# A change to a kernel

A Trainium2 kernel in raw Bass. Each change is traced through the code before it is run; then its result is given, and at the end why.

## The inputs

The reference program's inputs, by name, type and shape:

~~~text
x: float32 [8, 256, 128]
ctx_1024: float32 [8, 512, 128]
mask_BxSxS2_bf0: bool [8, 256, 512]
g_xattn: float32 [1]
g_ffn: float32 [1]
L0_xattn_W_Q: float32 [128, 128]
L0_xattn_W_K: float32 [128, 128]
L0_xattn_W_V: float32 [128, 128]
L0_xattn_W_O: float32 [128, 128]
L0_ffn_Wg: float32 [128, 8]
L0_ffn_W1: float32 [8, 128, 256]
L0_ffn_b1: float32 [8, 256]
L0_ffn_W2: float32 [8, 256, 128]
L0_ffn_b2: float32 [8, 128]
~~~

## The kernel

This version passes the check below. Parts that the changes do not touch are left out, as marked.

~~~python
from contextlib import ExitStack
import concourse.bass as bass
from concourse import mybir
F32 = mybir.dt.float32
BF16 = mybir.dt.bfloat16
U8 = mybir.dt.uint8
U32 = mybir.dt.uint32
I32 = mybir.dt.int32
ALU = mybir.AluOpType
ACT = mybir.ActivationFunctionType
AX_X = mybir.AxisListType.X
P = 128
B = 8
S = 256
S2 = 512
D = 128
H = 16
DK = D // H
QT = S // P
KC = S2 // P
PAIRS = H // 2
E = 8
HC = 2
VW = 32
UNITS = 2 * PAIRS
GROUPS = 4
# ... lines 27 to 46 stand in the diff
        self.n = 2 * r + off
        self.turn = r + off // 2
        self.par = off % 2
        self.first = isinstance(self.n, int) and self.n == 0
# ... lines 51 to 53 left out
def count(batch, per, k):
    return per * batch.n + k
def hold(engine, semaphore, value):
    engine.wait_ge(semaphore, value)
    engine.nop(nofuse=True)
# ... lines 59 to 70 left out
def build(nc, x, ctxT, mask, gates, wqT, wkT, wvT, woT, wg, w1, b1, w2, b2, eye, out):
    with ExitStack() as stack:
        def sb(name, shape, dt):
            return stack.enter_context(nc.sbuf_tensor(name, shape, dt))
# ... lines 75 to 80 left out
        maskb = [sb(f"maskb{p}", [P, QT, S2], BF16) for p in range(2)]
        k_stack = [sb(f"k_stack{p}", [P, PAIRS, S2], BF16) for p in range(2)]
        q_stack = [sb(f"q_stack{p}", [P, PAIRS, S], BF16) for p in range(2)]
        v_sb = [sb(f"v_sb{p}", [P, KC, H, VW], F32) for p in range(2)]
        k_parts = sb("k_parts", [P, 3, S2], BF16)
        q_parts = sb("q_parts", [P, 3, S], BF16)
        k_rest = sb("k_rest", [P, S2], F32)
        q_rest = sb("q_rest", [P, S], F32)
        probs = sb("probs", [P, 2, 4, 2, 2 * S], F32)
        eye_f = sb("eye_f", [P, P], F32)
        eye_b = sb("eye_b", [P, P], BF16)
# ... lines 92 to 96 left out
        w1_sb = sb("w1_sb", [P, E, HC * P], F32)
        w2_sb = sb("w2_sb", [P, E, HC, D], F32)
# ... lines 99 to 101 left out
        gate_t = sb("gate_t", [P, 2], F32)
# ... lines 103 to 111 left out
        xn2T = [sb(f"xn2T{p}", [P, S], F32) for p in range(2)]
        row_max = sb("row_max", [P, QT, 2, PAIRS], F32)
# ... lines 114 to 116 left out
        att_sb = sb("att_sb", [P, 2, S], F32)
        den = sb("den", [P, 16], F32)
        rden = sb("rden", [P, 16], F32)
# ... lines 120 to 126 stand in the diff
        expert_sum = sb("expert_sum", [P, QT], F32)
        expert_inv = sb("expert_inv", [P, QT], F32)
        expert_p = sb("expert_p", [P, QT, E], F32)
        top_p = sb("top_p", [P, QT, 8], F32)
        top_i = sb("top_i", [P, QT, 8], U32)
        top_f = sb("top_f", [P, QT, 2], F32)
# ... lines 133 to 139 stand in the diff
        any_flag = sb("any_flag", [1, 1], I32)
        bank = [stack.enter_context(nc.psum_tensor(f"bank{i}", [P, 512], F32)) for i in range(4, 8)]
# ... lines 142 to 149 stand in the diff
        w_in = sem("w_in")
        mask_in = sem("mask_in")
# ... lines 152 to 155 left out
        q_scratch_out = sem("q_scratch_out")
        k_scratch_out = sem("k_scratch_out")
        stack_in = [[sem(f"stack_in{p}_{half}") for half in range(2)] for p in range(2)]
        neg_max_in = [[sem(f"neg_max_in{p}_{half}") for half in range(2)] for p in range(2)]
        out_done = sem("out_done")
        stack_ones = sem("stack_ones")
        v_filled = sem("v_filled")
        numbers_set = sem("numbers_set")
        eye_b_set = sem("eye_b_set")
        half_set = sem("half_set")
# ... lines 166 to 174 left out
        xnT_ready = sem("xnT_ready")
        q_mm = sem("q_mm")
        k_mm = sem("k_mm")
        v_mm = sem("v_mm")
        q1_ready = sem("q1_ready")
        q_rest_ready = sem("q_rest_ready")
        q_low_ready = sem("q_low_ready")
        k1_ready = sem("k1_ready")
        k_rest_ready = sem("k_rest_ready")
        k_low_ready = sem("k_low_ready")
        v_ready = sem("v_ready")
        maskb_ready = sem("maskb_ready")
        mx_mm = sem("mx_mm")
        mx_read = sem("mx_read")
        neg_max_step = sem("neg_max_step")
        neg_max_mm = sem("neg_max_mm")
        neg_maxT_ready = sem("neg_maxT_ready")
        st_mm = sem("st_mm")
        probs_ready = sem("probs_ready")
        av_mm = sem("av_mm")
        att_ready = sem("att_ready")
        attT_mm = sem("attT_mm")
        den_step = sem("den_step")
        att_n_ready = sem("att_n_ready")
        att_nT_mm = sem("att_nT_mm")
        att_nT_ready = sem("att_nT_ready")
        proj_mm = sem("proj_mm")
        x2_ready = sem("x2_ready")
# ... lines 203 to 206 left out
        xn2T_ready = sem("xn2T_ready")
        logits_mm = sem("logits_mm")
        logits_step = sem("logits_step")
        logits_read = sem("logits_read")
        expert_e_ready = sem("expert_e_ready")
        route_step = sem("route_step")
        route_ready = sem("route_ready")
        routeT_mm = sem("routeT_mm")
        routeT_ready = sem("routeT_ready")
        b2_mm = sem("b2_mm")
        acc_set = sem("acc_set")
        h_mm = sem("h_mm")
        h_ready = sem("h_ready")
        y_mm = sem("y_mm")
        acc_step = sem("acc_step")
        out_ready = sem("out_ready")
        block = stack.enter_context(nc.Block())
        @block.sync
        def _(sp):
# ... lines 226 to 232 left out
            def load_mask(n):
                if not n.early:
                    hold(sp, maskb_ready, count(n, 1, -1))
                sp.dma_start(mask_sb[n.par][:, :, :], mask_tiles[:, n.tiles(), :]).then_inc(batch_mask_in[n.par], 16)
            sp.dma_start(x_all[:, 0:QT, :], x_tiles[:, 0:QT, :]).then_inc(x_in, 16)
            for dst, src in ((eye_f, eye), (wq_sb, wqT), (wk_sb, wkT), (wv_sb, wvT)):
                sp.dma_start(dst[:, :], src).then_inc(w_in, 16)
# ... lines 240 to 268 stand in the diff
                    hold(sp, neg_max_in[a.par][half], 16 * MAX_DMAS * a.turn)
                sp.dma_start(max_scratch[a.par, half], neg_maxT[:, :]).then_inc(max_scratch_out, 16)
                hold(sp, max_scratch_out, count(a, 32, 16 * (half + 1)))
                rows = max_scratch[a.par, half].rearrange("(m j i) n -> j m i n", j=2, i=HALF)
                for j in range(2):
                    r0 = 64 * j + QK_ROWS
# ... lines 275 to 297 left out
            for dst, src in ((wo_sb[:, :], woT), (wg_sb[:, :], wg), (w1_sb[:, :, :], w1), (b1_sb[:, :, :], b1),
                             (w2_sb[:, :, :, :], w2), (b2_sb[:, :], b2)):
                sp.dma_start(dst, src).then_inc(ffn_in, 16)
            later_steps(sp, step)
            sp.wait_ge(out_done, 16 * B)
# ... lines 303 to 323 stand in the diff
            def rstd(n, step_sem, dst, ready):
                hold(gp, step_sem, count(n, 5, 5))
                gp.tensor_tensor(dst[:, :], var_eps[:, :], minus_half[:, :], ALU.pow).then_inc(ready, 1)
            def mask_bias(a):
                if not a.early:
                    gp.wait_ge(st_mm, count(a, 2 * UNITS, -2 * UNITS))
                hold(gp, batch_mask_in[a.par], 16 * (a.turn + 1))
                gp.tensor_scalar(maskb[a.par][:, :, :], mask_sb[a.par][:, :, :], MASKED, 1.0, ALU.mult, ALU.mult
                                 ).then_inc(maskb_ready, 1)
# ... lines 333 to 338 stand in the diff
                    low_parts(p, q_parts, q_rest, q_rest_ready, q_low_ready, q_scratch_out)
                if c:
# ... lines 341 to 383 stand in the diff
                if v == 0:
# ... lines 385 to 405 stand in the diff
                for t in range(QT):
                    mm = pe.transpose(out_t[0:M_ROWS * 2 * HALF, t * P:(t + 1) * P],
                                      neg_max_parts[:, t, :, :].rearrange("p m h -> p (m h)"), eye_b[:, :])
                mm.then_inc(neg_max_mm, 1)
            def scores(b, u, masked):
# ... lines 411 to 417 stand in the diff
                        r0, ch = 64 * j, 2 * half + cc
                        rows = QK_ROWS + M_ROWS
                        mm = pe.matmul(st_bank[:, j, cc * S:(cc + 1) * S],
                                       k_stack[b.par][r0:r0 + rows, i, ch * P:(ch + 1) * P],
                                       q_stack[b.par][r0:r0 + rows, i, :], start=True, stop=True, skip_group_check=masked)
                        if masked:
                            for t in range(QT):
                                mm = pe.matmul(st_bank[:, j, cc * S + t * P:cc * S + (t + 1) * P],
                                               maskb[b.par][:, t, ch * P:(ch + 1) * P], eye_b[:, :],
# ... lines 427 to 457 stand in the diff
                        mm = pe.transpose(misc[:, k * P:(k + 1) * P], att_sb[:, gl, t * P:(t + 1) * P], eye_f[:, :])
                mm.then_inc(attT_mm, 1)
# ... lines 460 to 483 stand in the diff
            def gate(c):
                pe.wait_ge(xn2T_ready, count(c, 1, 1))
                for t in range(QT):
# ... lines 487 to 498 stand in the diff
                for t in range(QT):
# ... lines 500 to 570 stand in the diff
            pe.wait_ge(k_rest_ready, 1)
            pe.transpose(misc[0:1, 0:P], any_col[:, :], eye_f[:, :]).then_inc(any_mm, 1)
# ... lines 573 to 579 left out
        def _(act):
            act.wait_ge(ffn_in, 16)
            act.activation(gate_t[:, :], gates_sb[:, :], ACT.Tanh).then_inc(gates_set, 1)
            def copy_xnT(a):
                act.wait_ge(xnT_mm, count(a, 1, 1))
                act.copy(xnT[:, :], misc[:, 0:S]).then_inc(xnT_ready, 1)
# ... lines 586 to 592 stand in the diff
                if a.first:
                    act.wait_ge(v_filled, 4)
                if not a.early:
                    act.wait_ge(av_mm, count(a, 4, -4))
                act.copy(v_sb[a.par][:, :, :, 0:DK].rearrange("p c h d -> p (c h) d"),
                         misc[:, :].rearrange("p (c d) -> p c d", d=DK)).then_inc(v_ready, 1)
# ... lines 599 to 606 left out
            def copy_heads(b, hh):
                act.wait_ge(av_mm, count(b, 4, 2 * hh + 2))
                if not (b.first and hh == 0):
                    act.wait_ge(attT_mm, count(b, 2, hh))
                act.copy(att_sb[:, :, :].rearrange("p g s -> p (g s)"), av_bank[:, :]).then_inc(att_ready, 1)
# ... lines 612 to 614 left out
            def copy_x2T(c):
                act.wait_ge(xn2T_mm, count(c, 1, 1))
                act.copy(xn2T[c.par][:, :], misc[:, 0:S]).then_inc(xn2T_ready, 1)
            def route_exp(c):
                act.wait_ge(logits_read, count(c, 1, 1))
                act.activation(expert_e[:, :, :], logit_d[:, :, :], ACT.Exp).then_inc(expert_e_ready, 1)
            def copy_routeT(c):
                act.wait_ge(routeT_mm, count(c, 1, 1))
# ... lines 623 to 667 stand in the diff
        @block.vector
        def _(dve):
# ... lines 670 to 686 left out
            def rest(a, high, parts, dst, width, low, ready):
                dve.wait_ge(high, count(a, 1, 1))
# ... lines 689 to 698 stand in the diff
                dve.tensor_scalar(neg_max[:, :, :, :], row_max[:, :, :, pairs], LOWEST, -1.0, ALU.max, ALU.mult
                                  ).then_inc(neg_max_step, 1)
                dve.wait_ge(neg_max_step, count(a, 6, 3 * half + 1))
                if not (a.first and half == 0):
                    dve.wait_ge(neg_max_mm, count(a, 2, half))
                src = neg_max[:, :, :, :].rearrange("p t j i -> p t (j i)")
                dve.tensor_copy(neg_max_parts[:, :, 0, :], src).then_inc(neg_max_step, 1)
                dve.wait_ge(neg_max_step, count(a, 6, 3 * half + 2))
                dve.tensor_tensor(neg_max_parts[:, :, 1, :], src, neg_max_parts[:, :, 0, :], ALU.subtract
                                  ).then_inc(neg_max_step, 1)
            def copy_maxT(n, half):
                dve.wait_ge(neg_max_mm, count(n, 2, half + 1))
                if not (n.first and half == 0):
                    dve.wait_ge(max_scratch_out, count(n, 32, 16 * half))
                dve.tensor_copy(neg_maxT[:, :], misc[:, :].bitcast(BF16)[0:M_ROWS * 2 * HALF, 0:S]
                                ).then_inc(neg_maxT_ready, 1)
            def normalise(b, hh):
                dve.wait_ge(attT_mm, count(b, 2, hh + 1))
                heads = misc[:, :].rearrange("p (k w) -> p k w", w=VW)
                dve.tensor_scalar(den[:, :], heads[:, :, DK], 1e-30, None, ALU.max).then_inc(den_step, 1)
                dve.wait_ge(den_step, count(b, 4, 2 * hh + 1))
                dve.reciprocal(rden[:, :], den[:, :]).then_inc(den_step, 1)
                dve.wait_ge(den_step, count(b, 4, 2 * hh + 2))
                if hh == 0 and not b.first:
                    dve.wait_ge(att_nT_mm, count(b, 1, 0))
                half = H // 2
                dve.tensor_tensor(
                    att_n[:, :, hh * 64:(hh + 1) * 64].rearrange("p t (h d) -> p t h d", d=DK),
                    misc[:, :].rearrange("p (t h w) -> p t h w", t=QT, h=half)[:, :, :, 0:DK],
                    rden[:, :].rearrange("p (t h) -> p t h", t=QT).unsqueeze(3).to_broadcast([P, QT, half, DK]),
                    ALU.mult).then_inc(att_n_ready, 1)
# ... lines 730 to 745 left out
            def route(c):
# ... lines 747 to 763 left out
                link(dve.tensor_copy(top_f[:, :, :], top_i[:, :, 0:2]))
                for m in range(2):
# ... lines 766 to 778 stand in the diff
                        dve.wait_ge(acc_set, count(c, 1, 1))
                        dve.wait_ge(route_ready, count(c, 1, 1))
                    else:
# ... lines 782 to 830 stand in the diff
            first_step(step)
            dve.wait_ge(mask_in, 16)
            dve.tensor_reduce(any_col[:, :], mask_all[:, :, :].rearrange("p t k -> p (t k)").bitcast(I32), AX_X, ALU.max
# ... lines 834 to 839 left out
            dve.wait_ge(numbers_set, 1)
            later_steps(dve, step)
def kernel(x, ctx_1024, mask_BxSxS2_bf0, g_xattn, g_ffn, L0_xattn_W_Q, L0_xattn_W_K, L0_xattn_W_V, L0_xattn_W_O,
           L0_ffn_Wg, L0_ffn_W1, L0_ffn_b1, L0_ffn_W2, L0_ffn_b2):
    import numpy as np
# ... lines 845 to 851 stand in the diff
        "mask": np.asarray(mask_BxSxS2_bf0),
        "gates": np.ascontiguousarray(np.broadcast_to(
            np.concatenate([np.asarray(g_xattn), np.asarray(g_ffn)])[None, :], (P, 2))),
# ... lines 855 to 872 left out
~~~

## The check

Each version is built for the chip and then run in the instruction-level simulator with its race detector on. The run must end, and the outputs must be finite and agree with the reference within bounds. A version can fail by a data race, a semaphore race, a deadlock, NaN or inf, wrong values, a read of memory that it has not written, or a refusal by the build. The simulator fills memory that was never written with NaN and refuses most reads of bytes that still belong to an earlier tile.

## Change 1, to the kernel above

~~~diff
--- before.py
+++ after.py
@@ -27,20 +27,23 @@
 SCALE = 1.0 / float(DK) ** 0.5
 EPS = 1e-5
 MASKED = -1e30
+TWO_ONES = 1.0 + 0x3F80 * 2.0 ** -23
 LOWEST = -1e29
-K_PARTS = [0, 0, 0, 1, 1, 2]
-Q_PARTS = [0, 1, 2, 0, 1, 0]
-TERMS = len(K_PARTS)
+Q_RUNS = [(0, 3, 1), (0, 2, 1), (0, 1, 1)]
+K_RUNS = [(0, 1, 3), (1, 1, 2), (2, 1, 1)]
+TERMS = 6
 QK_ROWS = TERMS * DK
 M_ROWS = 2
-STACK_DMAS = 2 * (TERMS + TERMS)
+SCRATCH_DMAS = 2 * len(Q_RUNS)
+STACK_DMAS = 2 * 2
 MAX_DMAS = 2
 HALF = PAIRS // 2
 MX_UNITS = [(i, qt) for i in range(PAIRS) for qt in range(QT)]
-HIDDEN_SLOTS = {9: 0, 11: 1, 13: 2, 15: 3, 1: 4, 3: 5, 5: 6, 7: 7}
-OUT_SLOTS = {13: 0, 1: 1, 5: 2, 8: 3}
-ADD_SLOTS = {14: 0, 2: 1, 6: 2, 9: 3}
-OUT_NEXT = 10
+HIDDEN_SLOTS = {11 + 2 * x: x for x in range(3)}
+LATER_HIDDEN_SLOTS = {2 * x - 5: x for x in range(3, E)}
+OUT_SLOTS = {14: 0}
+LATER_OUT_SLOTS = {2 * x - 2: x for x in range(1, E)}
+ADD_SLOTS = {4 * p + 1: p for p in range(E // 2)}
 ROUTE_STEPS = 9
 class Batch:
     def __init__(self, r, off):
@@ -120,7 +123,7 @@
         att_n = sb("att_n", [P, QT, D], F32)
         att_nT = sb("att_nT", [P, S], F32)
         h_sb = sb("h_sb", [P, 4, HC, S], F32)
-        acc = sb("acc", [P, QT, D], F32)
+        acc = [sb(f"acc{p}", [P, QT, D], F32) for p in range(2)]
         logit_top = sb("logit_top", [P, QT, 8], F32)
         logit_d = sb("logit_d", [P, QT, E], F32)
         expert_e = sb("expert_e", [P, QT, E], F32)
@@ -133,7 +136,7 @@
         is_top = sb("is_top", [P, 2, QT, E], F32)
         chosen = sb("chosen", [P, QT, E], F32)
         expert_no = sb("expert_no", [P, QT, E], F32)
-        route_w = sb("route_w", [P, QT, E], F32)
+        route_w = [sb(f"route_w{p}", [P, QT, E], F32) for p in range(2)]
         route_wT = sb("route_wT", [E, S], F32)
         any_col = sb("any_col", [P, 1], F32)
         any_row = sb("any_row", [1, 1], F32)
@@ -142,8 +145,8 @@
         st_bank = stack.enter_context(nc.psum_tensor("st_bank", [P, 2, 512], F32))
         mx_bank = stack.enter_context(nc.psum_tensor("mx_bank", [P, 2, 512], F32))
         av_bank, h_bank, y_bank, misc = bank
-        k_scratch = nc.dram_tensor("k_scratch", [2, 3, P, S2], BF16, kind="Internal").ap()
-        q_scratch = nc.dram_tensor("q_scratch", [2, 3, P, S], BF16, kind="Internal").ap()
+        k_scratch = nc.dram_tensor("k_scratch", [2, 2, TERMS * DK, PAIRS, S2], BF16, kind="Internal").ap()
+        q_scratch = nc.dram_tensor("q_scratch", [2, 2, TERMS * DK, PAIRS, S], BF16, kind="Internal").ap()
         max_scratch = nc.dram_tensor("max_scratch", [2, 2, M_ROWS * 2 * HALF, S], BF16, kind="Internal").ap()
         x_in = sem("x_in")
         x_rest_in = sem("x_rest_in")
@@ -240,29 +243,35 @@
             sp.dma_start(mask_all[:, :, :], mask_tiles).then_inc(mask_in, 16)
             sp.dma_start(gates_sb[:, :], gates).then_inc(ffn_in, 16)
             sp.dma_start(x_all[:, QT:, :], x_tiles[:, QT:, :]).then_inc(x_rest_in, 16)
-            jobs = ((q_parts, q_scratch, q_stack, Q_PARTS, q1_ready, q_low_ready, q_scratch_out),
-                    (k_parts, k_scratch, k_stack, K_PARTS, k1_ready, k_low_ready, k_scratch_out))
+            jobs = ((q_parts, q_scratch, q_stack, Q_RUNS, q1_ready, q_low_ready, q_scratch_out),
+                    (k_parts, k_scratch, k_stack, K_RUNS, k1_ready, k_low_ready, k_scratch_out))
             def write_scratch(p):
-                for parts, scratch, _, _, high, low, written in jobs:
+                for parts, scratch, _, runs, high, low, written in jobs:
                     hold(sp, high, count(p, 1, 1))
                     hold(sp, low, count(p, 2, 2))
                     if not p.early:
                         hold(sp, stack_in[p.par][1], 16 * STACK_DMAS * p.turn)
-                    sp.dma_start(scratch[p.par].rearrange("t p n -> p t n"), parts[:, :, :]).then_inc(written, 16)
+                    for j in range(2):
+                        t0 = 0
+                        for part, n, copies in runs:
+                            src = parts[64 * j:64 * j + 64, part:part + n, :]
+                            if copies > 1:
+                                src = src.to_broadcast([64, copies, parts.shape[2]])
+                            t1 = t0 + n * copies
+                            dst = scratch[p.par, j, t0 * DK:t1 * DK].rearrange("(t d) i n -> (d i) t n", d=DK)
+                            sp.dma_start(dst, src).then_inc(written, 16)
+                            t0 = t1
             def read_stacks(p, half):
                 if p.early:
                     sp.wait_ge(stack_ones, 2)
                 else:
                     hold(sp, st_mm, count(p, 2 * UNITS, -4 * UNITS + UNITS * (half + 1)))
-                for _, scratch, rows, order, _, _, written in jobs:
-                    hold(sp, written, count(p, 16, 16))
-                    pairs = slice(half * HALF, (half + 1) * HALF)
+                pairs = slice(half * HALF, (half + 1) * HALF)
+                for _, scratch, rows, _, _, _, written in jobs:
+                    hold(sp, written, count(p, 16 * SCRATCH_DMAS, 16 * SCRATCH_DMAS))
                     for j in range(2):
-                        for t, part in enumerate(order):
-                            c0 = 64 * j + DK * HALF * half
-                            src = scratch[p.par, part, c0:c0 + DK * HALF, :].rearrange("(i d) n -> d i n", d=DK)
-                            r0 = 64 * j + DK * t
-                            sp.dma_start(rows[p.par][r0:r0 + DK, pairs, :], src).then_inc(stack_in[p.par][half], 16)
+                        sp.dma_start(rows[p.par][64 * j:64 * j + QK_ROWS, pairs, :], scratch[p.par, j, :, pairs, :]
+                                     ).then_inc(stack_in[p.par][half], 16)
             def max_rows(a, half):
                 hold(sp, neg_maxT_ready, count(a, 2, half + 1))
                 if not a.early:
@@ -303,21 +312,19 @@
         @block.gpsimd
         def _(gp):
             gp.memset(minus_half[:, :], -0.5).then_inc(half_set, 1)
-            for p in range(2):
-                gp.memset(k_stack[p][:, :, :], 1.0).then_inc(stack_ones, 1)
-            gp.iota(expert_no[:, :, :], pattern=[[0, QT], [1, E]], base=0, channel_multiplier=0,
-                    allow_small_or_imprecise_dtypes=True).then_inc(numbers_set, 1)
-            for p in range(2):
-                gp.memset(v_sb[p][:, :, :, :], 0.0).then_inc(v_filled, 1)
-            gp.wait_ge(v_filled, 2)
-            for p in range(2):
-                gp.memset(v_sb[p][:, :, :, DK:DK + 1], 1.0).then_inc(v_filled, 1)
-            gp.wait_ge(w_in, 64)
-            gp.tensor_copy(eye_b[:, :], eye_f[:, :]).then_inc(eye_b_set, 1)
+            gp.wait_ge(half_set, 1)
+            def constants():
+                for p in range(2):
+                    gp.memset(k_stack[p][:, :, :].rearrange("p i n -> p (i n)").bitcast(F32), TWO_ONES
+                              ).then_inc(stack_ones, 1)
+                gp.wait_ge(w_in, 64)
+                gp.tensor_copy(eye_b[:, :], eye_f[:, :]).then_inc(eye_b_set, 1)
+                gp.iota(expert_no[:, :, :], pattern=[[0, QT], [1, E]], base=0, channel_multiplier=0,
+                        allow_small_or_imprecise_dtypes=True).then_inc(numbers_set, 1)
             def low_parts(a, parts, rest, rest_ready, low_ready, written):
                 gp.wait_ge(rest_ready, count(a, 1, 1))
                 if not a.first:
-                    hold(gp, written, count(a, 16, 0))
+                    hold(gp, written, count(a, 16 * SCRATCH_DMAS, 0))
                 gp.tensor_scalar(parts[:, 1, :], rest[:, :], 1.0, 1.0, ALU.mult, ALU.mult).then_inc(low_ready, 1)
                 gp.wait_ge(low_ready, count(a, 2, 1))
                 gp.tensor_tensor(parts[:, 2, :], rest[:, :], parts[:, 1, :], ALU.subtract).then_inc(low_ready, 1)
@@ -333,6 +340,8 @@
             def step(p, a, b, c, d):
                 if p:
                     rstd(p, ln1_step, rstd1, rstd1_ready)
+                if not a and not c:
+                    constants()
                 if a:
                     mask_bias(a)
                 if p:
@@ -341,43 +350,38 @@
                     rstd(c, ln2_step, rstd2, rstd2_ready)
                 if p:
                     low_parts(p, k_parts, k_rest, k_rest_ready, k_low_ready, k_scratch_out)
-            gp.wait_ge(half_set, 1)
             first_step(step)
             later_steps(gp, step)
         @block.tensor
         def _(pe):
-            def transpose_x(p, a, b, c):
+            def transpose_x(p, b):
                 pe.wait_ge(xn_ready, count(p, 1, 1))
                 if p.first:
                     pe.wait_ge(w_in, 64)
-                elif c:
-                    pe.wait_ge(att_n_ready, count(c, 2, 2))
-                elif b:
+                if b:
                     pe.wait_ge(neg_maxT_ready, count(b, 2, 2))
                 for t in range(QT):
                     mm = pe.transpose(misc[:, t * P:(t + 1) * P], xn[:, t, :], eye_f[:, :])
                 mm.then_inc(xnT_mm, 1)
-            def project_q(p, c):
+            def project_q(p):
                 pe.wait_ge(xnT_ready, count(p, 1, 1))
-                if c:
-                    pe.wait_ge(att_nT_ready, count(c, 1, 1))
                 pe.matmul(misc[:, 0:S], wq_sb[:, :], xnT[:, :], start=True, stop=True).then_inc(q_mm, 1)
             def project_k(p, c):
                 pe.wait_ge(ctx_in[p.par], 16 * (p.turn + 1))
                 pe.wait_ge(q_rest_ready, count(p, 1, 1))
                 if c:
-                    pe.wait_ge(x2_ready, count(c, 1, 1))
+                    pe.wait_ge(att_n_ready, count(c, 2, 2))
                 pe.matmul(misc[:, :], wk_sb[:, :], ctx_sb[p.par][:, :], start=True, stop=True).then_inc(k_mm, 1)
             def project_v(a, p, c):
                 if c:
-                    pe.wait_ge(logits_read, count(c, 1, 1))
+                    pe.wait_ge(att_nT_ready, count(c, 1, 1))
                 elif p:
                     pe.wait_ge(k_rest_ready, count(p, 1, 1))
                 for ch in range(KC):
                     mm = pe.matmul(misc[:, ch * P:(ch + 1) * P], ctx_sb[a.par][:, ch * P:(ch + 1) * P], wv_sb[:, :],
                                    start=True, stop=True)
                 mm.then_inc(v_mm, 1)
-            def max_scores(a, v, masked):
+            def max_scores(a, v, masked, spare):
                 i, qt = MX_UNITS[v]
                 if v % (UNITS // 2) == 0:
                     pe.wait_ge(stack_in[a.par][v // (UNITS // 2)], 16 * STACK_DMAS * (a.turn + 1))
@@ -385,21 +389,30 @@
                     if masked:
                         pe.wait_ge(eye_b_set, 1)
                         pe.wait_ge(maskb_ready, count(a, 1, 1))
-                if not (a.first and v == 0):
+                target = st_bank if spare and v % 2 else mx_bank
+                if spare:
+                    if v >= 2:
+                        pe.wait_ge(mx_read, count(a, UNITS, v - 1))
+                else:
                     pe.wait_ge(mx_read, count(a, UNITS, v))
                 for j in range(2):
                     r0 = 64 * j
-                    mm = pe.matmul(mx_bank[:, j, :], q_stack[a.par][r0:r0 + QK_ROWS, i, qt * P:(qt + 1) * P],
+                    mm = pe.matmul(target[:, j, :], q_stack[a.par][r0:r0 + QK_ROWS, i, qt * P:(qt + 1) * P],
                                    k_stack[a.par][r0:r0 + QK_ROWS, i, :], start=True, stop=not masked)
                 if masked:
                     for j in range(2):
-                        mm = pe.matmul(mx_bank[:, j, :], eye_b[:, :], maskb[a.par][:, qt, :], start=False, stop=True)
+                        mm = pe.matmul(target[:, j, :], eye_b[:, :], maskb[a.par][:, qt, :], start=False, stop=True)
                 mm.then_inc(mx_mm, 1)
-            def transpose_max(n, half, c):
+            def transpose_max(n, half, c, d):
                 pe.wait_ge(neg_max_step, count(n, 6, 3 * (half + 1)))
                 if half == 0:
                     pe.wait_ge(eye_b_set, 1)
-                    pe.wait_ge(v_ready, count(n, 1, 1))
+                    if c:
+                        pe.wait_ge(x2_ready, count(c, 1, 1))
+                    else:
+                        pe.wait_ge(v_ready, count(n, 1, 1))
+                elif d:
+                    pe.wait_ge(acc_set, count(d, 1, 1))
                 elif c:
                     pe.wait_ge(att_n_ready, count(c, 2, 1))
                 out_t = misc[:, :].bitcast(BF16)
@@ -411,7 +424,9 @@
                 i, half = divmod(u, 2)
                 if u % (UNITS // 2) == 0:
                     pe.wait_ge(neg_max_in[b.par][u // (UNITS // 2)], 16 * MAX_DMAS * (b.turn + 1))
-                if not (b.first and u == 0):
+                if b.first and u == 0:
+                    pe.wait_ge(mx_read, UNITS)
+                else:
                     pe.wait_ge(probs_ready, count(b, 2 * UNITS, 2 * u))
                 for cc in range(2):
                     for j in range(2):
@@ -427,31 +442,36 @@
                                                start=False, stop=True, skip_group_check=True)
                         if cc == 1:
                             mm.then_inc(st_mm, 1)
-            def values(b, g):
-                pe.wait_ge(probs_ready, count(b, 2 * UNITS, 8 * (g + 1)))
-                if g == 0:
-                    pe.wait_ge(v_ready, count(b, 1, 1))
-                if g % 2 == 0 and not (b.first and g == 0):
-                    pe.wait_ge(att_ready, count(b, 2, g // 2))
-                for ch in range(KC):
-                    for jj in range(4):
-                        unit = 2 * (jj // 2) + ch // 2
-                        cc = ch % 2
-                        mm = pe.matmul(av_bank[VW * jj:VW * (jj + 1), (g % 2) * S:(g % 2 + 1) * S],
-                                       v_sb[b.par][:, ch, 4 * g + jj, :],
-                                       probs[:, g % 2, unit, jj % 2, cc * S:(cc + 1) * S],
-                                       start=(ch == 0), stop=(ch == KC - 1), skip_group_check=True)
-                mm.then_inc(av_mm, 1)
-            def transpose_heads(n, hh, a, b, c):
+            def values(b, g, ch):
+                if ch == 0:
+                    pe.wait_ge(probs_ready, count(b, 2 * UNITS, 8 * (g + 1)))
+                    if g == 0:
+                        pe.wait_ge(v_ready, count(b, 1, 1))
+                    if g % 2 == 0 and not (b.first and g == 0):
+                        pe.wait_ge(att_ready, count(b, 2, g // 2))
+                for jj in range(4):
+                    unit = 2 * (jj // 2) + ch // 2
+                    cc = ch % 2
+                    mm = pe.matmul(av_bank[VW * jj:VW * (jj + 1), (g % 2) * S:(g % 2 + 1) * S],
+                                   v_sb[b.par][:, ch, 4 * g + jj, :],
+                                   probs[:, g % 2, unit, jj % 2, cc * S:(cc + 1) * S],
+                                   start=(ch == 0), stop=(ch == KC - 1), skip_group_check=True)
+                if ch == KC - 1:
+                    mm.then_inc(av_mm, 1)
+            def transpose_heads(n, hh, p, a, b, c, d):
                 pe.wait_ge(att_ready, count(n, 2, hh + 1))
-                if hh == 1 and b:
-                    pe.wait_ge(neg_maxT_ready, count(b, 2, 2))
                 if hh == 1:
-                    pe.wait_ge(att_n_ready, count(n, 2, 1))
-                if hh == 0 and c:
-                    pe.wait_ge(acc_set, count(c, 1, 1))
-                if hh == 0 and a:
-                    pe.wait_ge(neg_maxT_ready, count(a, 2, 1))
+                    if p:
+                        pe.wait_ge(q_rest_ready, count(p, 1, 1))
+                    elif b:
+                        pe.wait_ge(neg_maxT_ready, count(b, 2, 2))
+                    elif d:
+                        pe.wait_ge(acc_set, count(d, 1, 1))
+                else:
+                    if c:
+                        pe.wait_ge(logits_read, count(c, 1, 1))
+                    elif a:
+                        pe.wait_ge(neg_maxT_ready, count(a, 2, 1))
                 for t in range(QT):
                     for gl in range(2):
                         k = 2 * t + gl
@@ -460,24 +480,24 @@
             def transpose_normed(c, p):
                 pe.wait_ge(att_n_ready, count(c, 2, 2))
                 if p:
-                    pe.wait_ge(xnT_ready, count(p, 1, 1))
+                    pe.wait_ge(k_rest_ready, count(p, 1, 1))
                 for t in range(QT):
                     mm = pe.transpose(misc[:, t * P:(t + 1) * P], att_n[:, t, :], eye_f[:, :])
                 mm.then_inc(att_nT_mm, 1)
-            def project_out(c, p):
+            def project_out(c, a):
                 pe.wait_ge(att_nT_ready, count(c, 1, 1))
                 if c.first:
                     pe.wait_ge(ffn_in, 16 * 7)
-                if p:
-                    pe.wait_ge(q_rest_ready, count(p, 1, 1))
+                if a:
+                    pe.wait_ge(v_ready, count(a, 1, 1))
                 for t in range(QT):
                     mm = pe.matmul(misc[:, t * P:(t + 1) * P], att_nT[:, t * P:(t + 1) * P], wo_sb[:, :],
                                    start=True, stop=True)
                 mm.then_inc(proj_mm, 1)
-            def transpose_x2(c, p):
+            def transpose_x2(c, a):
                 pe.wait_ge(xn2_ready, count(c, 1, 1))
-                if p:
-                    pe.wait_ge(k_rest_ready, count(p, 1, 1))
+                if a:
+                    pe.wait_ge(neg_maxT_ready, count(a, 2, 1))
                 for t in range(QT):
                     mm = pe.transpose(misc[:, t * P:(t + 1) * P], xn2[:, t, :], eye_f[:, :])
                 mm.then_inc(xn2T_mm, 1)
@@ -487,12 +507,12 @@
                     mm = pe.matmul(misc[:, t * E:(t + 1) * E], xn2T[c.par][:, t * P:(t + 1) * P], wg_sb[:, :],
                                    start=True, stop=True)
                 mm.then_inc(logits_mm, 1)
-            def transpose_route(c, a):
+            def transpose_route(c, b):
                 pe.wait_ge(route_ready, count(c, 1, 1))
-                if a:
-                    pe.wait_ge(neg_maxT_ready, count(a, 2, 1))
-                for t in range(QT):
-                    mm = pe.transpose(misc[0:E, t * P:(t + 1) * P], route_w[:, t, :], eye_f[:, :])
+                if b:
+                    pe.wait_ge(att_n_ready, count(b, 2, 1))
+                for t in range(QT):
+                    mm = pe.transpose(misc[0:E, t * P:(t + 1) * P], route_w[c.par][:, t, :], eye_f[:, :])
                 mm.then_inc(routeT_mm, 1)
             def bias2(c):
                 pe.wait_ge(routeT_ready, count(c, 1, 1))
@@ -500,71 +520,79 @@
                     mm = pe.matmul(misc[:, t * P:(t + 1) * P], route_wT[:, t * P:(t + 1) * P], b2_sb[:, :],
                                    start=True, stop=True)
                 mm.then_inc(b2_mm, 1)
-            def hidden(c, x_):
-                if not (c.first and x_ == 0):
-                    pe.wait_ge(h_ready, count(c, 2 * E, 2 * x_))
+            def hidden(n, x_, spare):
+                if x_ == 0:
+                    pe.wait_ge(xn2T_ready, count(n, 1, 1))
+                if spare:
+                    bank_x = mx_bank[:, x_ % 2, :]
+                    pe.wait_ge(mx_read, B * UNITS)
+                    pe.wait_ge(h_ready, count(n, 2 * E, 2 * x_ - 2))
+                else:
+                    bank_x = h_bank[:, :]
+                    if not (n.first and x_ == 0):
+                        pe.wait_ge(h_ready, count(n, 2 * E, 2 * x_))
                 for ch in range(HC):
-                    mm = pe.matmul(h_bank[:, ch * S:(ch + 1) * S], w1_sb[:, x_, ch * P:(ch + 1) * P], xn2T[c.par][:, :],
-                                   start=True, stop=True)
+                    mm = pe.matmul(bank_x[:, ch * S:(ch + 1) * S], w1_sb[:, x_, ch * P:(ch + 1) * P],
+                                   xn2T[n.par][:, :], start=True, stop=True)
                 mm.then_inc(h_mm, 1)
-            def expert_out(c, p):
-                pe.wait_ge(h_ready, count(c, 2 * E, 4 * p + 4))
-                if not (c.first and p == 0):
-                    pe.wait_ge(acc_step, count(c, 2 * E, 4 * p))
-                for el in range(2):
-                    for t in range(QT):
-                        k = 2 * el + t
-                        for ch in range(HC):
-                            mm = pe.matmul(y_bank[:, k * P:(k + 1) * P],
-                                           h_sb[:, (2 * p + el) % 4, ch, t * P:(t + 1) * P],
-                                           w2_sb[:, 2 * p + el, ch, :], start=(ch == 0), stop=(ch == HC - 1))
+            def expert_out(n, x_):
+                pe.wait_ge(h_ready, count(n, 2 * E, 2 * x_ + 2))
+                el = x_ % 2
+                if el == 0 and not (n.first and x_ == 0):
+                    pe.wait_ge(acc_step, count(n, 2 * E, 2 * x_))
+                for t in range(QT):
+                    k = 2 * el + t
+                    for ch in range(HC):
+                        mm = pe.matmul(y_bank[:, k * P:(k + 1) * P], h_sb[:, x_ % 4, ch, t * P:(t + 1) * P],
+                                       w2_sb[:, x_, ch, :], start=(ch == 0), stop=(ch == HC - 1))
                 mm.then_inc(y_mm, 1)
             def step_of(masked):
                 def step(p, a, b, c, d):
                     for slot in range(UNITS):
-                        late = slot < UNITS // 2
-                        x_batch = d if late else c
                         if b:
                             scores(b, slot, masked)
-                        if slot == 0:
-                            if c:
-                                values(c, 3)
-                            if b:
-                                transpose_max(b, 1, c)
-                        if c and slot == 1:
-                            transpose_heads(c, 1, a, b, None)
-                        if p and slot == 2:
-                            transpose_x(p, a, b, c)
-                        if c and slot == 3:
+                        if a:
+                            max_scores(a, slot, masked, spare=not b)
+                        if slot < 4 and c:
+                            values(c, 3, slot)
+                        if slot >= 4 and b:
+                            values(b, slot // 4 - 1, slot % 4)
+                        if c and slot in HIDDEN_SLOTS:
+                            hidden(c, HIDDEN_SLOTS[slot], spare=not a)
+                        if d and slot in LATER_HIDDEN_SLOTS:
+                            hidden(d, LATER_HIDDEN_SLOTS[slot], spare=not a)
+                        if c and slot in OUT_SLOTS:
+                            expert_out(c, OUT_SLOTS[slot])
+                        if d and slot in LATER_OUT_SLOTS:
+                            expert_out(d, LATER_OUT_SLOTS[slot])
+                        if b and slot == 0:
+                            transpose_max(b, 1, c, d)
+                        if p and slot == 1:
+                            transpose_x(p, b)
+                        if p and slot == 3:
+                            project_q(p)
+                        if c and slot == 4:
+                            transpose_heads(c, 1, p, a, b, None, d)
+                        if p and slot == 5:
+                            project_k(p, c)
+                        if c and slot == 6:
                             transpose_normed(c, p)
-                        if p and slot == 4:
-                            project_q(p, c)
-                        if c and slot == 5:
-                            project_out(c, p)
-                        if p and slot == 6:
-                            project_k(p, c)
-                        if c and slot == 7:
-                            transpose_x2(c, p)
-                        if a:
-                            max_scores(a, slot, masked)
+                        if a and slot == 7:
+                            project_v(a, p, c)
                         if c and slot == 8:
+                            project_out(c, a)
+                        if a and slot == 9:
+                            transpose_max(a, 0, c, None)
+                        if c and slot == 10:
+                            transpose_x2(c, a)
+                        if c and slot == 11:
                             gate(c)
-                        if a and slot == 9:
-                            project_v(a, p, c)
-                        if a and slot == 10:
-                            transpose_max(a, 0, c)
-                        if c and slot == 11:
-                            transpose_route(c, a)
-                        if c and slot == 12:
+                        if b and slot == 12:
+                            transpose_heads(b, 0, None, a, None, c, None)
+                        if c and slot == 14:
+                            transpose_route(c, b)
+                        if c and slot == 15:
                             bias2(c)
-                        if b and slot == 13:
-                            transpose_heads(b, 0, a, None, c)
-                        if b and slot in (5, 9, 13):
-                            values(b, (slot - 5) // 4)
-                        if slot in OUT_SLOTS and (c if slot > OUT_NEXT else d):
-                            expert_out(c if slot > OUT_NEXT else d, OUT_SLOTS[slot])
-                        if x_batch and slot in HIDDEN_SLOTS:
-                            hidden(x_batch, HIDDEN_SLOTS[slot])
                 return step
             first_step(step_of(False))
             pe.wait_ge(any_col_set, 1)
@@ -586,7 +614,7 @@
             def high_part(a, mm, written, parts, width, ready):
                 act.wait_ge(mm, count(a, 1, 1))
                 if not a.first:
-                    act.wait_ge(written, count(a, 16, 0))
+                    act.wait_ge(written, count(a, 16 * SCRATCH_DMAS, 0))
                 act.copy(parts[:, 0, :], misc[:, 0:width]).then_inc(ready, 1)
             def copy_v(a):
                 act.wait_ge(v_mm, count(a, 1, 1))
@@ -623,45 +651,45 @@
                 act.copy(route_wT[:, :], misc[0:E, 0:S]).then_inc(routeT_ready, 1)
             def set_acc(c):
                 act.wait_ge(b2_mm, count(c, 1, 1))
-                if not c.first:
-                    act.wait_ge(out_ready, count(c, 1, 0))
-                act.copy(acc[:, :, :].rearrange("p t d -> p (t d)"), misc[:, 0:S]).then_inc(acc_set, 1)
-            def relu(c, x_):
-                if x_ % 2 == 0 and not (c.first and x_ < 4):
-                    act.wait_ge(y_mm, count(c, 4, x_ // 2 - 1))
-                act.wait_ge(h_mm, count(c, E, x_ + 1))
+                act.copy(acc[c.par][:, :, :].rearrange("p t d -> p (t d)"), misc[:, 0:S]).then_inc(acc_set, 1)
+            def relu(n, x_, spare):
+                bank_x = mx_bank[:, x_ % 2, :] if spare else h_bank[:, :]
+                if not (n.first and x_ < 4):
+                    act.wait_ge(y_mm, count(n, E, x_ - 3))
+                act.wait_ge(h_mm, count(n, E, x_ + 1))
                 for ch in range(HC):
-                    act.activation(h_sb[:, x_ % 4, ch, :], h_bank[:, ch * S:(ch + 1) * S], ACT.Relu,
+                    act.activation(h_sb[:, x_ % 4, ch, :], bank_x[:, ch * S:(ch + 1) * S], ACT.Relu,
                                    bias=b1_sb[:, x_, ch:ch + 1]).then_inc(h_ready, 1)
             def step(p, a, b, c, d):
                 for slot in range(UNITS):
-                    x_batch = d if slot < UNITS // 2 else c
                     if b:
                         exps(b, slot)
-                    if c and slot == 0:
+                    if c and slot == 3:
                         copy_heads(c, 1)
-                    if p and slot == 2:
+                    if b and slot == 11:
+                        copy_heads(b, 0)
+                    if c and slot in HIDDEN_SLOTS:
+                        relu(c, HIDDEN_SLOTS[slot], spare=not a)
+                    if d and slot in LATER_HIDDEN_SLOTS:
+                        relu(d, LATER_HIDDEN_SLOTS[slot], spare=not a)
+                    if p and slot == 1:
                         copy_xnT(p)
-                    if c and slot == 3:
+                    if p and slot == 3:
+                        high_part(p, q_mm, q_scratch_out, q_parts, S, q1_ready)
+                    if p and slot == 5:
+                        high_part(p, k_mm, k_scratch_out, k_parts, S2, k1_ready)
+                    if c and slot == 6:
                         copy_normed(c)
-                    if p and slot == 4:
-                        high_part(p, q_mm, q_scratch_out, q_parts, S, q1_ready)
-                    if p and slot == 6:
-                        high_part(p, k_mm, k_scratch_out, k_parts, S2, k1_ready)
-                    if c and slot == 7:
+                    if a and slot == 7:
+                        copy_v(a)
+                    if c and slot == 10:
                         copy_x2T(c)
-                    if c and slot == 8:
+                    if c and slot == 12:
                         route_exp(c)
-                    if a and slot == 9:
-                        copy_v(a)
-                    if b and slot == 10:
-                        copy_heads(b, 0)
-                    if c and slot == 11:
+                    if c and slot == 14:
                         copy_routeT(c)
-                    if c and slot == 12:
+                    if c and slot == 15:
                         set_acc(c)
-                    if x_batch and slot in HIDDEN_SLOTS:
-                        relu(x_batch, HIDDEN_SLOTS[slot])
             first_step(step)
             act.wait_ge(ffn_in, 16 * 7)
             later_steps(act, step)
@@ -689,10 +717,11 @@
                 if not a.first:
                     dve.wait_ge(low, count(a, 2, 0))
                 dve.tensor_tensor(dst[:, :], misc[:, 0:width], parts[:, 0, :], ALU.subtract).then_inc(ready, 1)
-            def reduce_max(a, v):
+            def reduce_max(a, v, spare):
                 i, qt = MX_UNITS[v]
+                source = st_bank if spare and v % 2 else mx_bank
                 dve.wait_ge(mx_mm, count(a, UNITS, v + 1))
-                dve.tensor_reduce(row_max[:, qt, :, i], mx_bank[:, :, :], AX_X, ALU.max).then_inc(mx_read, 1)
+                dve.tensor_reduce(row_max[:, qt, :, i], source[:, :, :], AX_X, ALU.max).then_inc(mx_read, 1)
             def negate_max(a, half):
                 dve.wait_ge(mx_read, count(a, UNITS, UNITS // 2 * (half + 1)))
                 pairs = slice(half * HALF, (half + 1) * HALF)
@@ -766,13 +795,11 @@
                     link(dve.tensor_tensor(is_top[:, m, :, :], expert_no[:, :, :],
                                            top_f[:, :, m:m + 1].to_broadcast([P, QT, E]), ALU.is_equal), m == 1)
                 link(dve.tensor_tensor(chosen[:, :, :], is_top[:, 0, :, :], is_top[:, 1, :, :], ALU.add))
-                if not c.first:
-                    dve.wait_ge(routeT_mm, count(c, 1, 0))
                 assert k[0] == ROUTE_STEPS
-                dve.tensor_tensor(route_w[:, :, :], chosen[:, :, :], expert_p[:, :, :], ALU.mult
+                dve.tensor_tensor(route_w[c.par][:, :, :], chosen[:, :, :], expert_p[:, :, :], ALU.mult
                                   ).then_inc(route_ready, 1)
             def add_experts(c, p):
-                dve.wait_ge(y_mm, count(c, 4, p + 1))
+                dve.wait_ge(y_mm, count(c, E, 2 * p + 2))
                 for el in range(2):
                     x_ = 2 * p + el
                     if x_ == 0:
@@ -782,49 +809,55 @@
                         dve.wait_ge(acc_step, count(c, 2 * E, 2 * x_))
                     for t in range(QT):
                         k = 2 * el + t
-                        dve.scalar_tensor_tensor(out=acc[:, t, :], in0=y_bank[:, k * P:(k + 1) * P],
-                                                 scalar=route_w[:, t, x_:x_ + 1], in1=acc[:, t, :],
+                        dve.scalar_tensor_tensor(out=acc[c.par][:, t, :], in0=y_bank[:, k * P:(k + 1) * P],
+                                                 scalar=route_w[c.par][:, t, x_:x_ + 1], in1=acc[c.par][:, t, :],
                                                  op0=ALU.mult, op1=ALU.add).then_inc(acc_step, 1)
             def finish(d):
                 dve.wait_ge(acc_step, count(d, 2 * E, 2 * E))
                 xt = x_all[:, d.tiles(), :]
-                dve.scalar_tensor_tensor(out=xt, in0=acc[:, :, :], scalar=gate_t[:, 1:2], in1=xt,
+                dve.scalar_tensor_tensor(out=xt, in0=acc[d.par][:, :, :], scalar=gate_t[:, 1:2], in1=xt,
                                          op0=ALU.mult, op1=ALU.add).then_inc(out_ready, 1)
             def step(p, a, b, c, d):
                 for slot in range(UNITS):
-                    if b and slot == 0:
-                        copy_maxT(b, 1)
                     if p and slot == 0:
                         statistics(p, ln1_step)
                     if p and slot == 1:
                         layernorm(p, rstd1_ready, rstd1, xn, xnT_mm, xn_ready)
-                    if c and slot == 1:
+                    if not a and not c and slot == 1:
+                        for q in range(2):
+                            dve.memset(v_sb[q][:, :, :, :], 0.0).then_inc(v_filled, 1)
+                        dve.wait_ge(v_filled, 2)
+                        for q in range(2):
+                            dve.memset(v_sb[q][:, :, :, DK:DK + 1], 1.0).then_inc(v_filled, 1)
+                    if a:
+                        reduce_max(a, slot, spare=not b)
+                    if b and slot == 0:
+                        copy_maxT(b, 1)
+                    if d and slot in ADD_SLOTS:
+                        add_experts(d, ADD_SLOTS[slot])
+                    if p and slot == 3:
+                        rest(p, q1_ready, q_parts, q_rest, S, q_low_ready, q_rest_ready)
+                    if c and slot == 4:
                         normalise(c, 1)
-                    if p and slot == 4:
-                        rest(p, q1_ready, q_parts, q_rest, S, q_low_ready, q_rest_ready)
-                    if c and slot == 5:
+                    if p and slot == 5:
+                        rest(p, k1_ready, k_parts, k_rest, S2, k_low_ready, k_rest_ready)
+                    if a and slot == 7:
+                        negate_max(a, 0)
+                    if c and slot == 8:
                         residual(c)
                         statistics(c, ln2_step)
-                    if p and slot == 6:
-                        rest(p, k1_ready, k_parts, k_rest, S2, k_low_ready, k_rest_ready)
-                    if c and slot == 6:
+                    if a and slot == 9:
+                        copy_maxT(a, 0)
+                    if c and slot == 9:
                         layernorm(c, rstd2_ready, rstd2, xn2, xn2T_mm, xn2_ready)
-                    if a:
-                        reduce_max(a, slot)
-                    if a and slot == 8:
-                        negate_max(a, 0)
-                    if c and slot == 8:
+                    if c and slot == 11:
                         logits(c)
-                    if slot in ADD_SLOTS and (c if slot > OUT_NEXT else d):
-                        add_experts(c if slot > OUT_NEXT else d, ADD_SLOTS[slot])
-                    if d and slot == 9:
+                    if b and slot == 12:
+                        normalise(b, 0)
+                    if c and slot == 12:
+                        route(c)
+                    if d and slot == 13:
                         finish(d)
-                    if c and slot == 9:
-                        route(c)
-                    if a and slot == 10:
-                        copy_maxT(a, 0)
-                    if b and slot == 13:
-                        normalise(b, 0)
                     if a and slot == 15:
                         negate_max(a, 1)
             dve.wait_ge(x_in, 16)
@@ -845,7 +878,7 @@
     import concourse.bacc as bacc
     from concourse.bass_utils import run_bass_kernel_spmd
     def pair_order(w):
-        return np.ascontiguousarray(np.asarray(w).T.reshape(D, PAIRS, 2, DK).transpose(0, 2, 1, 3).reshape(D, D))
+        return np.ascontiguousarray(np.asarray(w).T.reshape(D, PAIRS, 2, DK).transpose(0, 2, 3, 1).reshape(D, D))
     arrays = {
         "x": np.asarray(x),
         "ctxT": np.ascontiguousarray(np.asarray(ctx_1024).transpose(0, 2, 1)),
~~~

### Trace

1. Hunks in order.
- Constants: runs replace part lists; `STACK_DMAS` 24→4; new `SCRATCH_DMAS` = 6; `TWO_ONES`; expert slot tables redone.
- `acc` and `route_w` are doubled by parity. The DRAM scratches become [2,2,48,8,n].
- SP: six scratch writes per operand, four stack reads per half.
- GpSimd: k_stack ones, eye_b and the expert_no iota move into `constants()`, called under `if not a and not c`. The v_sb fills leave.
- PE: new misc order and waits; `spare` use of st_bank for maxima and mx_bank for hidden; values split by chunk; experts issued singly.
- ACT: new slots, `relu` wait per expert, `out_ready` wait dropped.
- DVE: v_sb fills arrive under `if not a and not c and slot == 1`; `routeT_mm` wait dropped; slots moved.
- Host: `pair_order` axis order.

2. Scratch layout. Do six terms survive? Q_RUNS gives parts 0,1,2 / 0,1 / 0, so [0,1,2,0,1,0]. K_RUNS gives [0,0,0,1,1,2]. Both equal the old lists. DK is 8, so 48 rows. `"(t d) i n -> (d i) t n"` merges d (stride 8n) with i (stride n), giving 64 rows, matching 64 source partitions. The host order (j, d, pair) puts partition 64j + 8d + i where d and i are wanted. The repeated source is a legal broadcast, and each destination is named once.

3. Counts. Writes: 2 j × 3 runs = 6 DMAs, 96 per batch; `high_part`, `low_parts` and `read_stacks` all use 16*6. Reads: 2 jobs × 2 j = 4 per half, which is `STACK_DMAS`. All waits are for full totals, as the Trainium skill's DMA page requires.

4. `TWO_ONES`: 1 + 0x3F80·2^-23 has bits 0x3F803F80, two bf16 ones. In the first step the memset follows `rstd(p)`, and `read_stacks` waits `stack_ones` 2. This closes for the first step.

5. Maxima with spare. `spare=not b` holds for batch 0 only. v=2 waits mx_read 1, v=15 waits 14: the reduction of v-2. The first `scores` waits `mx_read, UNITS`, so st_bank is free. Batch 1 at v=0 waits 16. Closed.

6. Misc chain with every batch present: max half 1 waits acc_set(d); x waits neg_maxT(b,2); q waits xnT_ready; heads(c,1) waits q_rest; k waits att_n; normed waits k_rest; v waits att_nT; out waits v_ready; max half 0 waits x2_ready; x2 waits neg_maxT(a,1); gate waits xn2T_ready; heads(b,0) waits logits_read; route waits att_n(b,1); bias waits routeT_ready. Each names the reader of the preceding use. In the tail with only c and d, heads(c,1) takes the `elif d` acc_set arm. Closed.

7. Experts. Out slots: x0 at 14, then x1..x7 at 0,2,…,12 of the next step. Hidden x3..x7 at 1,3,…,9. relu x4 (slot 3) needs y of x1 (slot 0); relu x7 (slot 9) needs x4 (slot 6); the next batch's x0 (slot 11) needs x5 (slot 8). Adds at 1,5,9,13 follow outs 0,4,8,12. `expert_out` x2 waits acc_step 4 from slot 1. No cycle appears. Spare banks: x waits h_ready 2x-2, the relu of x-2, which used the same parity bank; `mx_read, B * UNITS` clears the maxima. Closed.

8. Dropped waits. Does acc[n.par] get overwritten before finish(n-2)? set_acc(n) waits b2_mm(n), which comes through route_ready(n), issued on strict-FIFO VectorE after finish(n-2). route_w[n.par] was read by the transpose of n-2, and add_experts(n-2) waited acc_set(n-2), which follows that transpose. Both close.

9. Values by chunk. av_bank rows VW*jj are separate 32-partition quadrants, so a start clears only its own quadrant's bits; the other column half is already complete when g advances. PE slot 4 waits att_ready from ACT slot 3; copy_heads(b,0) at ACT slot 11 follows values(b,1) ending at slot 11. Closed.

10. When is `not a and not c` true? The step drivers are left out, but d must be a batch whose c step has passed: experts 3..7 and `finish` run only under d. With p=s, a=s-1, b=s-2, c=s-3, d=s-4 and B=8, step 0 has p only, which is true. Step 9 has c=6 and step 10 has c=7, both false. Step 11 must serve d=7: there is no batch 8 for c and no batch 10 for a, so the guard is true again. Nothing tests d or `p.first`. Thus `constants()` and the v_sb fills are issued a second time.

11. Does the second run collide? k_stack: the last reads are scores(7). GpSimd's last earlier wait, `hold(gp, step_sem, ...)` for ln2 of batch 7, follows residual(7), which follows the heads and values, hence all scores. Ordered. eye_b: its last PE reads come no later than those of scores(7). Ordered. v_sb: DVE in step 11 follows normalise(7,1), so values(7,3) is done.

12. expert_no. GpSimd runs `gp.iota(expert_no[:, :, :], ...)` after two memsets, a `w_in` wait already met and the eye_b copy. VectorE reads `expert_no[:, :, :]` in `is_top` of route(7), step 10, slot 12. That read comes after layernorm(7), transpose_x2, gate, logits and route_exp. GpSimd's last wait before the iota is ln2_step of batch 7, which is before all of these. No later GpSimd wait names anything after route(7). In the other direction, DVE's only wait on `numbers_set` is for 1, met by the first iota. So the second iota's write and route(7)'s read are unordered both ways. The bytes written equal the old ones, so values do not suffer, but the access pair is a race.

13. In step 11 `dve.wait_ge(v_filled, 2)` is already met (at least 4), so the ones memset also follows the zero memset with no real wait. Both are on VectorE; the Trainium skill's Vector page calls its queue strict FIFO but warns that its drain is no visibility fence. This pair is weaker than step 12 and is the same kind of fault.

14. Forecast. Layout, bank sharing, counts and the misc chain close. The repeated `constants()` in the drain step leaves expert_no written by GpSimd and read by VectorE with no order on any schedule. The one reservation is that the step driver is left out. The expected outcome is a data race reported near the end of the run.

Verdict before the run: it fails with a data race (chance of passing: 24 in 100).

### Result

The version failed with a data race.

~~~text
RaceCondition: Single-core race (core 0)
READ(expert_no) without proper synchronization with prior op WRITE(expert_no) which is Pool instruction #70, but this READ is only synchronized with Pool instructions through #66.
Prior Instruction I-792 :  PL Iota out=[dt.float32@expert_no_set:[[16, 128], [1, 16]]] pattern=[[0, 2], [1, 8]] base=0 channel_multiplier=0  update:S[numbers_set]++1
Current Instruction I-8518 : DVE TensorTensor out=[dt.float32@is_top_set:[[32, 128], [1, 16]]] in=[dt.float32@expert_no_set:[[16, 128], [1, 16]], dt.float32@top_f_set:[[4, 128], [2, 2], [0, 8]]] op=AluOpType.is_equal  update:S[route_step]++1
~~~

## Trying a fix

Steps 10 and 12 found this fault: Pool #70, Iota I-792, is the repeated write; #66, likely the last rstd, bounds what VectorE's is_top read I-8518 has synchronized with. A repair must run both fills in batch 0's step only, including the v_sb fills of step 13.

~~~diff
--- before.py
+++ after.py
@@ -341,5 +341,5 @@
                 if p:
                     rstd(p, ln1_step, rstd1, rstd1_ready)
-                if not a and not c:
+                if p and p.first:
                     constants()
                 if a:
@@ -824,5 +824,5 @@
                     if p and slot == 1:
                         layernorm(p, rstd1_ready, rstd1, xn, xnT_mm, xn_ready)
-                    if not a and not c and slot == 1:
+                    if p and p.first and slot == 1:
                         for q in range(2):
                             dve.memset(v_sb[q][:, :, :, :], 0.0).then_inc(v_filled, 1)
~~~

Only batch 0 has `first` set, and it is `p` in one step, so the fills stay where they were at the start and vanish from the drain step. Their counts, 2, 4, 1 and 1, still meet every printed wait. The risk is a left-out driver that passes batch 0 differently, or a fault in the last step, d alone, that the race hid; its expert waits close on recounting, so both weigh little. Chance of passing: 90 in 100.

The patched version passed the check.

The pass confirms that the reported race is gone; the patched version was not run on a chip. The patch cures the fault by dropping the drain step's writes, and it adds no wait and gives up no part of the change. No run tested the `v_sb` edit alone, so its need is unproven. The try's "must" is also too strong: a wait on GpSimd for route(7)'s reads of `expert_no`, placed before the second iota, would order the reported pair too. That batch 0 is `p` in just one step, and that #66 is `rstd`, are guesses at left-out lines, the latter marked likely.

## Why change 1 failed

The deciding rule comes from the code and the message: when one engine writes bytes that another reads, waits must order the two accesses, one way or the other. VectorE's threshold of 1 cannot cover a second increment, and GpSimd waits for nothing that follows the read. Before the change the iota stood once, ahead of all steps, so `dve.wait_ge(numbers_set, 1)` sufficed.

On a chip the second iota would store the values already there, and nothing printed reads the refilled `v_sb` afterwards. By the code, probably only the checker objects; not run.

The trace in hindsight. Steps 10 and 12 decided it, and both hold.

Step 7 has three false counts. `act.wait_ge(y_mm, count(n, E, x_ - 3))` asks for x-3 outputs, so the newest needed is expert x-4.
- "relu x4 (slot 3) needs y of x1 (slot 0)": it needs one, x0, at slot 14 of the step before.
- "relu x7 (slot 9) needs x4 (slot 6)": it needs four, through x3, at slot 4.
- "the next batch's x0 (slot 11) needs x5 (slot 8)": it needs five, through x4, at slot 6.

The true waits are looser, so the finding of no cycle stands.

Step 10 rested on the left-out driver; the message and the passing run fit its reading. Step 13's suspected second fault, the repeated `v_sb` fill, is not named by the message; the patched version removes it. Step 13 also cites the wrong page: "strict FIFO" stands on the TensorE and PSUM pages, and the Vector page's warning is about a read after a write, not two writes.

To carry over. When one-time setup moves into a pipelined step under a guard on absent stages, evaluate the guard in the drain steps as well as the first. Check whether readers' waits with a fixed threshold still cover a second write, or whether that write waits for the earlier reads.
